# A change to a kernel

A Trainium2 kernel in Tile for eight cores. Each change is traced through the code before it is run; then its result is given, and at the end why.

## The inputs

From the reference program:

~~~python
kernel_name = 'mk_decoder_preln_d1_seqx_r4_a8ff14'
~~~

The reference program's inputs, by name, type and shape, before any split over the cores:

~~~text
x: bfloat16 [8, 512, 256]
ctx_1024: bfloat16 [8, 512, 256]
L0_attn_Wqkv: bfloat16 [256, 768]
L0_attn_bqkv: bfloat16 [768]
L0_attn_Wln: bfloat16 [256, 256]
L0_attn_bln: bfloat16 [256]
L0_xattn_Wq: bfloat16 [1024, 256]
L0_xattn_bq: bfloat16 [1024]
L0_xattn_Wk: bfloat16 [1024, 256]
L0_xattn_bk: bfloat16 [1024]
L0_xattn_Wv: bfloat16 [1024, 256]
L0_xattn_bv: bfloat16 [1024]
L0_xattn_Wo: bfloat16 [256, 1024]
L0_xattn_bo: bfloat16 [256]
L0_ffn_router_w: bfloat16 [256, 16]
L0_ffn_router_b: bfloat16 [16]
L0_ffn_w1: bfloat16 [16, 256, 512]
L0_ffn_b1: bfloat16 [16, 512]
L0_ffn_w2: bfloat16 [16, 512, 256]
L0_ffn_b2: bfloat16 [16, 256]
~~~

## The kernel

This version passes the check below.

~~~python
import concourse.bass as bass
from concourse import mybir
from concourse.dve_ops import TENSOR_SCALAR_MUL_SAT
from concourse.masks import make_identity
BF = mybir.dt.bfloat16
F32 = mybir.dt.float32
ACT = mybir.ActivationFunctionType
ALU = mybir.AluOpType
AX = mybir.AxisListType
def input_shard_spec():
    b = ("core_a", "core_b", "hbm")
    return {"x": (b, None, None), "ctx_1024": (b, None, None)}
def kernel(tc, ins, outs):
    nc = tc.nc
    out = outs[0]
    SC = 640
    with (
        tc.tile_pool(name="cst", bufs=1) as cst,
        tc.tile_pool(name="wrk", bufs=2) as wrk,
        tc.tile_pool(name="sml", bufs=4) as sml,
        tc.tile_pool(name="ps", bufs=4, space=bass.MemoryType.PSUM) as ps,
        tc.tile_pool(name="pb", bufs=2, space=bass.MemoryType.PSUM) as pb,
    ):
        ones = cst.tile([128, 512], BF, name="ones")
        nc.gpsimd.memset(ones[:], 1.0)
        def load(eng, dst, src):
            eng.dma_start(out=dst, in_=src)
        x = cst.tile([128, 4, 256], BF, name="x")
        xsrc = ins["x"][0].rearrange("(t p) c -> p t c", p=128)
        load(nc.sync, x[:, 0:2], xsrc[:, 0:2])
        load(nc.scalar, x[:, 2:4], xsrc[:, 2:4])
        wqkv = cst.tile([128, 2, 768], BF, name="wqkv")
        load(nc.sync, wqkv[:], ins["L0_attn_Wqkv"].rearrange("(k p) n -> p k n", p=128))
        rowp = cst.tile([128, 768 + 256 + 256 + 16], BF, name="rowp")
        nc.gpsimd.memset(rowp[:], 0.0)
        brow = cst.tile([96, 128], BF, name="brow")
        off = 0
        for n, ln in (("attn_bqkv", 768), ("attn_bln", 256), ("xattn_bo", 256), ("ffn_router_b", 16)):
            load(nc.gpsimd, rowp[0:1, off : off + ln], ins["L0_" + n].rearrange("(o j) -> o j", o=1))
            off += ln
        load(nc.scalar, brow[88:94], ins["L0_attn_bqkv"].rearrange("(j p) -> j p", p=128))
        load(nc.sync, brow[0:64], ins["L0_ffn_b1"].rearrange("e (j p) -> (e j) p", p=128))
        for i, n in enumerate(("bq", "bk", "bv")):
            load((nc.scalar, nc.sync, nc.scalar)[i], brow[64 + 8 * i : 72 + 8 * i], ins["L0_xattn_" + n].rearrange("(j p) -> j p", p=128))
        ctx = cst.tile([128, 4, 256], BF, name="ctx")
        load(nc.scalar, ctx[:], ins["ctx_1024"][0].rearrange("(t p) c -> p t c", p=128))
        wln = cst.tile([128, 2, 256], BF, name="wln")
        load(nc.sync, wln[:], ins["L0_attn_Wln"].rearrange("(k p) n -> p k n", p=128))
        wn = {}
        wall = cst.tile([128, 4, 2048], BF, name="wall", tag="big16")
        for i, n in enumerate(("Wk", "Wv", "Wq")):
            wn[n] = wall[:, i, :].rearrange("p (i n) -> p i n", i=8)
            load((nc.sync, nc.scalar, nc.sync)[i], wn[n], ins["L0_xattn_" + n].rearrange("(k p) n -> p k n", p=128))
        wo = wall[:, 3, :].rearrange("p (k n) -> p k n", k=2)
        load(nc.scalar, wo, ins["L0_xattn_Wo"].rearrange("(k p) n -> p k n", p=128))
        rw = cst.tile([128, 2, 16], BF, name="rw")
        load(nc.sync, rw[:], ins["L0_ffn_router_w"].rearrange("(k p) n -> p k n", p=128))
        b2 = cst.tile([16, 256], BF, name="b2")
        load(nc.sync, b2[:], ins["L0_ffn_b2"][:, :])
        w1 = cst.tile([128, 16, 2, 512], BF, name="w1")
        w2 = cst.tile([128, 16, 4, 256], BF, name="w2")
        for g in range(4):
            load(nc.sync, w1[:, 4 * g : 4 * g + 4], ins["L0_ffn_w1"][4 * g : 4 * g + 4].rearrange("e (k p) n -> p e k n", p=128))
            load(nc.sync, w2[:, 4 * g : 4 * g + 4], ins["L0_ffn_w2"][4 * g : 4 * g + 4].rearrange("e (k p) n -> p e k n", p=128))
        ident = cst.tile([128, 128], BF, name="ident")
        make_identity(nc, ident[:])
        warmp = pb.tile([128, 1024], F32, name="sc")
        for i in range(16):
            nc.tensor.matmul(warmp[:, 0:512], ones[:, 0:128], ones[:], start=True, stop=True)
        mhalf = cst.tile([128, 1], F32, name="mhalf")
        nc.gpsimd.memset(mhalf[:], -0.5)
        phalf4 = cst.tile([128, 4], F32, name="phalf4")
        nc.gpsimd.memset(phalf4[:], 0.5)
        triu = cst.tile([128, 128], BF, name="triu")
        nc.gpsimd.affine_select(out=triu[:], in_=ones[:, 0:128], compare_op=ALU.is_ge, fill=0.0, base=0, pattern=[[1, 128]], channel_multiplier=-1)
        rowc = cst.tile([16, 49], BF, name="rowc")
        nc.gpsimd.memset(rowc[:, 32:33], 1.0)
        fours = cst.tile([16, 16], BF, name="fours")
        nc.gpsimd.memset(fours[:], 4.0)
        nc.gpsimd.affine_select(out=rowc[:, 0:16], in_=fours[:], compare_op=ALU.is_equal, fill=0.0, base=0, pattern=[[1, 16]], channel_multiplier=-1)
        nc.gpsimd.affine_select(out=rowc[:, 16:32], in_=fours[:], compare_op=ALU.is_gt, fill=0.0, base=0, pattern=[[1, 16]], channel_multiplier=-1)
        nc.gpsimd.affine_select(out=rowc[:, 33:49], in_=ones[0:16, 0:16], compare_op=ALU.is_ge, fill=0.0, base=0, pattern=[[1, 16]], channel_multiplier=-1)
        apad = cst.tile([128, 4, 97], BF, name="apad")
        nc.gpsimd.memset(apad[:], 0.0)
        nc.gpsimd.memset(apad[:, :, 64:65], -1.0)
        nc.gpsimd.memset(apad[:, :, 96:97], -1.0)
        rank = cst.tile([128, 4, 17], F32, name="rank")
        nc.gpsimd.memset(rank[:, :, 16:17], 0.0)
        bmap = cst.tile([97, SC], BF, name="bmap")
        nc.gpsimd.memset(bmap[:], 0.0)
        nc.gpsimd.memset(bmap[32:33, :], 1.0)
        nc.gpsimd.iota(bmap[64:65, :], pattern=[[128, SC // 128], [0, 128]], base=0, channel_multiplier=0, allow_small_or_imprecise_dtypes=True)
        nc.gpsimd.iota(bmap[96:97, :], pattern=[[0, SC // 128], [1, 128]], base=1, channel_multiplier=0, allow_small_or_imprecise_dtypes=True)
        mcol = cst.tile([97, 1], F32, name="mcol")
        nc.gpsimd.memset(mcol[:], 0.0)
        def layernorm(src, t, dst):
            st = sml.tile([128, 6], F32, name="st")
            nc.vector.bn_stats(out=st[:], in_=src)
            mv = sml.tile([128, 2], F32, name="mv")
            nc.vector.bn_aggr(out=mv[:], in_=st[:])
            rs = sml.tile([128, 1], F32, name="rs")
            nc.vector.tensor_scalar(out=rs[:], in0=mv[:, 1:2], scalar1=1e-5, scalar2=None, op0=ALU.add)
            nc.gpsimd.tensor_tensor(out=rs[:], in0=rs[:], in1=mhalf[:], op=ALU.pow)
            nc.vector.tensor_scalar(out=dst, in0=src, scalar1=mv[:, 0:1], scalar2=rs[:, 0:1], op0=ALU.subtract, op1=ALU.mult)
        def transp(dst, src, n, eng, big=False):
            p = pb.tile([128, n, 128], BF, name="sc") if big else ps.tile([128, n, 128], BF, name="ps")
            for i in range(n):
                nc.tensor.transpose(p[:, i, :], src(i), ident[:])
            if eng is nc.scalar:
                eng.copy(out=dst, in_=p[:])
            else:
                eng.tensor_copy(out=dst, in_=p[:])
        def ln_transposed(src, name, keep=None, big=False):
            xn = cst.tile([128, 4, 256], BF, name=name, tag="xn")
            xT = cst.tile([128, 2, 512], BF, name=name + "T", tag="xnT")
            for t in range(4):
                layernorm(src[:, t, :], t, xn[:, t, :])
                transp(xT[:, :, t * 128 : (t + 1) * 128], lambda i: xn[:, t, i * 128 : (i + 1) * 128], 2, nc.scalar if t % 2 else nc.vector, big)
                if keep:
                    keep(2)
            return xn, xT
        bcol = cst.tile([128, 96], F32, name="bcol")
        p = ps.tile([128, 96], BF, name="ps")
        nc.tensor.transpose(p[:, 0:94], brow[0:94, :], ident[0:94, 0:94])
        nc.vector.tensor_copy(out=bcol[:, 0:94], in_=p[:, 0:94])
        b1c, bqc, bkc, bvc, bavc = bcol[:, 0:64], bcol[:, 64:72], bcol[:, 72:80], bcol[:, 80:88], bcol[:, 92:94]
        wc = cst.tile([128, 2, 2, 256], BF, name="wc")
        msum = sml.tile([128, 4], F32, name="msum")
        for k in range(2):
            for s in range(2):
                sl = wqkv[:, k, s * 256 : (s + 1) * 256]
                i = k * 2 + s
                nc.vector.tensor_reduce(out=msum[:, i : i + 1], in_=sl, axis=AX.X, op=ALU.add)
        nc.vector.tensor_scalar(out=msum[:], in0=msum[:], scalar1=1.0 / 256, scalar2=None, op0=ALU.mult)
        for k in range(2):
            for s in range(2):
                i = k * 2 + s
                nc.vector.tensor_scalar(out=wc[:, k, s, :], in0=wqkv[:, k, s * 256 : (s + 1) * 256], scalar1=msum[:, i : i + 1], scalar2=None, op0=ALU.subtract)
        bsum = sml.tile([1, 1], F32, name="bsum")
        nc.vector.tensor_reduce(out=bsum[:], in_=rowp[0:1, 256:512], axis=AX.X, op=ALU.add)
        nc.vector.tensor_scalar(out=bsum[:], in0=bsum[:], scalar1=1.0 / 256, scalar2=None, op0=ALU.mult)
        nc.vector.tensor_scalar(out=rowp[0:1, 256:512], in0=rowp[0:1, 256:512], scalar1=bsum[:, 0:1], scalar2=None, op0=ALU.subtract)
        bqm = sml.tile([128, 2], BF, name="bqm")
        nc.vector.tensor_copy(out=bqm[:], in_=bcol[:, 88:90])
        rowb = cst.tile([128, 512], BF, name="rowb")
        bqz = cst.tile([128, 2], F32, name="bqz")
        def biases():
            p = ps.tile([128, 512], F32, name="ps")
            nc.tensor.matmul(p[:], ones[:, 0:128], rowp[:, 512:1024], start=True, stop=True)
            nc.vector.tensor_copy(out=rowb[:], in_=p[:])
            p = ps.tile([128, 2], F32, name="ps")
            for i in range(2):
                nc.tensor.matmul(p[:], ones[:, 0:128], bqm[:, i : i + 1].broadcast_to([128, 2]), start=(i == 0), stop=(i == 1))
            nc.vector.scalar_tensor_tensor(out=bqz[:], in0=p[:], scalar=-1.0 / 256, in1=bcol[:, 88:90], op0=ALU.mult, op1=ALU.add)
        xn, xnT = ln_transposed(x, "xn")
        biases()
        x1 = cst.tile([128, 4, 256], F32, name="x1")
        for t in range(4):
            nc.gpsimd.tensor_tensor(out=x1[:, t, :], in0=x[:, t, :], in1=rowb[:, 256:512], op=ALU.add)
        a1 = cst.tile([128, 6, 1024], BF, name="a1", tag="a1")
        qsq = a1[:, 0, :].rearrange("p (a b) -> p a b", a=2)
        q4 = a1[:, 1, :].rearrange("p (a b) -> p a b", a=2)
        vT = a1[:, 2, :].rearrange("p (a b) -> p a b", a=2)
        for m in range(2):
            p = ps.tile([128, 512], F32, name="ps")
            for k in range(2):
                nc.tensor.matmul(p[:], wc[:, k, 0, m * 128 : (m + 1) * 128], xnT[:, k, :], start=(k == 0), stop=(k == 1))
            nc.scalar.activation(out=qsq[:, m, :], in_=p[:], func=ACT.Square, bias=bqz[:, m : m + 1])
            nc.gpsimd.tensor_tensor(out=q4[:, m, :], in0=qsq[:, m, :], in1=qsq[:, m, :], op=ALU.mult)
            p = ps.tile([128, 512], F32, name="ps")
            for k in range(2):
                nc.tensor.matmul(p[:], wqkv[:, k, 512 + m * 128 : 512 + (m + 1) * 128], xnT[:, k, :], start=(k == 0), stop=(k == 1))
            nc.scalar.activation(out=vT[:, m, :], in_=p[:], func=ACT.Identity, bias=bavc[:, m : m + 1])
        for t in range(4):
            pA = ps.tile([128, 256], F32, name="ps")
            for d in range(2):
                nc.tensor.matmul(pA[:], vT[:, d, t * 128 : (t + 1) * 128], wln[:, d, :], start=(d == 0), stop=(d == 1))
            nc.vector.tensor_tensor(out=x1[:, t, :], in0=pA[:], in1=x1[:, t, :], op=ALU.add)
        k2 = a1[:, 3, :].rearrange("p (a b) -> p a b", a=4)
        k4 = a1[:, 4, :].rearrange("p (a b) -> p a b", a=4)
        v = a1[:, 5, :].rearrange("p (a b) -> p a b", a=4)
        for t in range(4):
            ts = slice(t * 128, (t + 1) * 128)
            p = ps.tile([128, 512], F32, name="ps")
            for k in range(2):
                nc.tensor.matmul(p[:, 0:256], xnT[:, k, ts], wc[:, k, 1, :], start=(k == 0), stop=False)
            nc.tensor.matmul(p[:, 0:256], ones[:, 0:128], rowp[:, 256:512], start=False, stop=True)
            for k in range(2):
                nc.tensor.matmul(p[:, 256:512], xnT[:, k, ts], wqkv[:, k, 512:768], start=(k == 0), stop=(k == 1))
            ksq = wrk.tile([128, 256], F32, name="ksq")
            sk = sml.tile([128, 1], F32, name="sk")
            nc.scalar.activation(out=ksq[:], in_=p[:, 0:256], func=ACT.Square, accum_out=sk[:])
            nc.vector.tensor_tensor(out=v[:, t, :], in0=p[:, 256:512], in1=rowb[:, 0:256], op=ALU.add)
            rk = sml.tile([128, 1], F32, name="rk")
            nc.vector.tensor_scalar(out=rk[:], in0=sk[:], scalar1=1e-7, scalar2=None, op0=ALU.add)
            nc.vector.reciprocal(out=rk[:], in_=rk[:])
            nc.vector.tensor_scalar(out=k2[:, t, :], in0=ksq[:], scalar1=rk[:, 0:1], scalar2=None, op0=ALU.mult)
            nc.gpsimd.tensor_tensor(out=k4[:, t, :], in0=k2[:, t, :], in1=k2[:, t, :], op=ALU.mult)
        wT, woT = {}, cst.tile([128, 8, 256], BF, name="woT")
        ctxT = cst.tile([128, 2, 512], BF, name="ctxT")
        def weight_t(n, engs):
            wT[n] = cst.tile([128, 2, 1024], BF, name=n + "T")
            for k in range(2):
                transp(wT[n][:, k, :].rearrange("p (i m) -> p i m", i=8), lambda i: wn[n][:, i, k * 128 : (k + 1) * 128], 8, engs[k])
        pq = ps.tile([128, 4, 2], F32, name="ps")
        for t in range(4):
            ts = slice(t * 128, (t + 1) * 128)
            for i, src in ((0, qsq), (1, q4)):
                for c in range(2):
                    nc.tensor.matmul(pq[:, t, i : i + 1], src[:, c, ts], ones[:, 0:1], start=(c == 0), stop=(c == 1))
        a = sml.tile([128, 4, 4], F32, name="a")
        nc.vector.tensor_copy(out=a[:, 0:2, :], in_=pq[:].rearrange("p t i -> p i t"))
        nc.vector.tensor_scalar(out=a[:, 2, :], in0=a[:, 0, :], scalar1=1e-7, scalar2=None, op0=ALU.add)
        nc.vector.reciprocal(out=a[:, 0, :], in_=a[:, 2, :])
        nc.gpsimd.tensor_tensor(out=a[:, 2, :], in0=a[:, 1, :], in1=phalf4[:], op=ALU.pow)
        nc.vector.tensor_tensor(out=a[:, 1, :], in0=a[:, 2, :], in1=a[:, 0, :], op=ALU.mult)
        nc.vector.tensor_scalar(out=a[:, 1, :], in0=a[:, 1, :], scalar1=1e-12, scalar2=None, op0=ALU.max)
        nc.vector.reciprocal(out=a[:, 2, :], in_=a[:, 1, :])
        nc.vector.scalar_tensor_tensor(out=a[:, 3, :], in0=a[:, 2, :], scalar=512.0 ** -0.5, in1=a[:, 0, :], op0=ALU.mult, op1=ALU.mult)
        for k in range(2):
            transp(ctxT[:, k, :].rearrange("p (i m) -> p i m", i=4), lambda i: ctx[:, i, k * 128 : (k + 1) * 128], 4, nc.scalar)
        weight_t("Wk", (nc.scalar, nc.scalar))
        kvT = cst.tile([128, 2, 256], BF, name="kvT")
        for d in range(2):
            p = ps.tile([128, 256], F32, name="ps")
            for t in range(4):
                nc.tensor.matmul(p[:], v[:, t, d * 128 : (d + 1) * 128], k2[:, t, :], start=(t == 0), stop=(t == 3))
            nc.vector.tensor_copy(out=kvT[:, d, :], in_=p[:])
        weight_t("Wv", (nc.scalar, nc.scalar))
        kvW = cst.tile([128, 2, 256], BF, name="kvW")
        pn = ps.tile([128, 2], F32, name="ps")
        for c in range(2):
            for t in range(4):
                nc.tensor.matmul(pn[:, c : c + 1], k4[:, t, c * 128 : (c + 1) * 128], ones[:, 0:1], start=(t == 0), stop=(t == 3))
        nk = sml.tile([128, 2], F32, name="nk")
        nc.vector.tensor_copy(out=nk[:], in_=pn[:])
        nc.gpsimd.tensor_tensor(out=nk[:], in0=nk[:], in1=phalf4[:, 0:2], op=ALU.pow)
        nc.vector.tensor_scalar(out=nk[:], in0=nk[:], scalar1=1e-12, scalar2=None, op0=ALU.max)
        nc.vector.reciprocal(out=nk[:], in_=nk[:])
        for c in range(2):
            p = ps.tile([128, 256], F32, name="ps")
            for d in range(2):
                nc.tensor.matmul(p[:], kvT[:, d, c * 128 : (c + 1) * 128], wln[:, d, :], start=(d == 0), stop=(d == 1))
            nc.vector.tensor_scalar(out=kvW[:, c, :], in0=p[:], scalar1=nk[:, c : c + 1], scalar2=None, op0=ALU.mult)
        weight_t("Wq", (nc.scalar, nc.vector))
        for t in range(4):
            ts = slice(t * 128, (t + 1) * 128)
            pB = ps.tile([128, 256], F32, name="ps")
            for c in range(2):
                nc.tensor.matmul(pB[:], qsq[:, c, ts], kvW[:, c, :], start=(c == 0), stop=(c == 1))
            nc.vector.scalar_tensor_tensor(out=x1[:, t, :], in0=pB[:], scalar=a[:, 3, t : t + 1], in1=x1[:, t, :], op0=ALU.mult, op1=ALU.add)
        KQ = cst.tile([128, 16, 512], BF, name="KT")
        KT, QT = KQ[:, 0:8], KQ[:, 8:16]
        def feat(dst, w, src, bias):
            for i in range(8):
                p = ps.tile([128, 512], F32, name="ps")
                for k in range(2):
                    nc.tensor.matmul(p[:], w[:, k, i * 128 : (i + 1) * 128], src[:, k, :], start=(k == 0), stop=(k == 1))
                if i % 2:
                    nc.scalar.activation(out=dst[:, i, :], in_=p[:], func=ACT.Identity, bias=bias[:, i : i + 1])
                else:
                    nc.vector.tensor_scalar(out=dst[:, i, :], in0=p[:], scalar1=bias[:, i : i + 1], scalar2=None, op0=ALU.add)
        xn2, xn2T = ln_transposed(x1, "xn2", big=True)
        feat(KT, wT["Wk"], ctxT, bkc)
        yT = cst.tile([128, 2, 4 * SC + 512], BF, name="yT", tag="a1")
        V = cst.tile([128, 4, 16, 65], BF, name="V")
        nc.gpsimd.memset(V[:, :, :, 64:65], 1.0)
        for t in range(4):
            for hh in range(2):
                p = ps.tile([128, 512], F32, name="ps")
                for k in range(2):
                    nc.tensor.matmul(p[:], ctxT[:, k, t * 128 : (t + 1) * 128], wT["Wv"][:, k, hh * 512 : (hh + 1) * 512], start=(k == 0), stop=(k == 1))
                dst, src = V[:, t, hh * 8 : hh * 8 + 8, 0:64], p[:].rearrange("p (h d) -> p h d", h=8)
                if hh and t % 2:
                    nc.vector.tensor_copy(out=dst, in_=src)
                else:
                    nc.scalar.copy(out=dst, in_=src)
        feat(QT, wT["Wq"], xn2T, bqc)
        for k in range(2):
            transp(woT[:, :, k * 128 : (k + 1) * 128], lambda i: wo[:, k, i * 128 : (i + 1) * 128], 8, nc.vector)
        bvb = cst.tile([128, 8], BF, name="bvb")
        nc.vector.tensor_copy(out=bvb[:], in_=bvc)
        p = ps.tile([1, 256], F32, name="ps")
        for i in range(8):
            nc.tensor.matmul(p[:], bvb[:, i : i + 1], woT[:, i, :], start=(i == 0), stop=(i == 7))
        bo2 = rowp[:, 1024:1280]
        nc.vector.tensor_tensor(out=bo2[0:1, :], in0=p[:], in1=bo2[0:1, :], op=ALU.add)
        OT = cst.tile([128, 8, 512], BF, name="OT")
        O = cst.tile([128, 4, 16, 64], BF, name="O", tag="big16")
        def mask(ap, n):
            nc.gpsimd.affine_select(out=ap, in_=ap, compare_op=ALU.is_ge, fill=0.0, base=0, pattern=([[0, n]] if n > 1 else []) + [[1, 128]], channel_multiplier=-1)
        rl = cst.tile([128, 64], F32, name="rl")
        x2 = cst.tile([128, 4, 256], F32, name="x2", tag="WvT")
        def scores(quad, P, ci):
            sc = pb.tile([128, 1024], F32, name="sc")
            if ci < 4:
                pr = quad * 2 + ci // 2
                r = slice(64 * (ci % 2), 64 * (ci % 2) + 64)
                for j, o in ((0, 0), (3, 512), (1, 640)):
                    nc.tensor.matmul(sc[:, o : o + 512 - 128 * j], KT[r, pr, j * 128 : (j + 1) * 128], QT[r, pr, j * 128 : 512], start=True, stop=True)
            else:
                for s in range(2):
                    for a in range(2):
                        pr = quad * 2 + a
                        r = slice(64 * s, 64 * s + 64)
                        o = s * 512 + a * 256
                        nc.tensor.matmul(sc[:, o : o + 256], KT[r, pr, 256:384], QT[r, pr, 256:512], start=True, stop=True)
            nc.scalar.activation(out=P[:, ci, :], in_=sc[:], func=ACT.Exp, scale=0.125)
            if ci < 4:
                mask(P[:, ci, :].rearrange("p (a b) -> p a b", a=2)[:, :, 0:128], 2)
                mask(P[:, ci, 640:768], 1)
            else:
                mask(P[:, ci, :].rearrange("p (a b) -> p a b", a=4)[:, :, 0:128], 4)
        def values(quad, P, t):
            def pblk(a, s, j):
                if j == 2:
                    return P[:, 4, s * 512 + a * 256 : s * 512 + a * 256 + 256]
                o = {0: 0, 3: 512, 1: 640}[j]
                return P[:, a * 2 + s, o : o + 512 - 128 * j]
            pO = ps.tile([128, 4, 65], F32, name="ps")
            for a in range(2):
                for s in range(2):
                    h = a * 2 + s
                    for j in range(t + 1):
                        nc.tensor.matmul(pO[:, h, :], pblk(a, s, j)[:, (t - j) * 128 : (t - j + 1) * 128], V[:, j, quad * 4 + h, :], start=(j == 0), stop=(j == t))
            rS = rl[:, quad * 16 + t * 4 : quad * 16 + t * 4 + 4]
            nc.vector.reciprocal(out=rS, in_=pO[:, :, 64])
            nc.vector.tensor_tensor(out=O[:, t, quad * 4 : quad * 4 + 4, :], in0=pO[:, :, 0:64], in1=rS.unsqueeze(2).broadcast_to([128, 4, 64]), op=ALU.mult)
        def turn(quad, t):
            pT = ps.tile([128, 2, 128], BF, name="ps")
            for a in range(2):
                nc.tensor.transpose(pT[:, a, :], O[:, t, quad * 4 + 2 * a : quad * 4 + 2 * a + 2, :].rearrange("p h d -> p (h d)"), ident[:])
            nc.vector.tensor_copy(out=OT[:, quad * 2 : quad * 2 + 2, t * 128 : (t + 1) * 128], in_=pT[:])
        def project(OT, quads, t):
            p = ps.tile([128, 256], F32, name="ps")
            first = quads[0] == 0
            if first:
                nc.tensor.matmul(p[:], ones[:, 0:128], bo2, start=True, stop=False)
            idx = [2 * q + a for q in quads for a in range(2)]
            for i in idx:
                nc.tensor.matmul(p[:], OT[:, i, t * 128 : (t + 1) * 128], woT[:, i, :], start=(i == idx[0] and not first), stop=(i == idx[-1]))
            nc.vector.tensor_tensor(out=x2[:, t, :], in0=p[:], in1=(x1 if first else x2)[:, t, :], op=ALU.add)
        Ps = {}
        def step(n):
            if 0 <= n < 16:
                values(n // 4, Ps[n // 4], n % 4)
            if 0 <= n - 1 < 16:
                turn((n - 1) // 4, (n - 1) % 4)
            q, t = (n - 2) // 4, (n - 2) % 4
            if q in (0, 1):
                project(OT, [q], t)
            elif q == 3:
                project(OT, [2, 3], t)
        for quad in range(4):
            Ps[quad] = wrk.tile([128, 5, 1024], BF, name="P")
            for ci in range(5):
                scores(quad, Ps[quad], ci)
                if quad and ci < 4:
                    step(4 * (quad - 1) + ci)
        for n in range(12, 18):
            step(n)
        for i in range(12):
            nc.gpsimd.memset(yT[:, i // 6, (i % 6) * 512 : (i % 6 + 1) * 512], 0.0)
        okm = cst.tile([128, 64], F32, name="okm")
        nc.vector.tensor_scalar(out=okm[:], in0=rl[:], scalar1=1e-30, scalar2=None, op0=ALU.is_ge)
        okb = cst.tile([128, 64], BF, name="okb")
        nc.vector.scalar_tensor_tensor(out=okb[:], in0=rl[:], scalar=1e25, in1=okm[:], op0=ALU.is_le, op1=ALU.mult)
        pk = ps.tile([1, 64], F32, name="ps")
        nc.tensor.matmul(pk[:], ones[:, 0:1], okb[:], start=True, stop=True)
        okc = cst.tile([1, 1], F32, name="okc")
        nc.vector.tensor_reduce(out=okc[:], in_=pk[:], axis=AX.X, op=ALU.add)
        iot = cst.tile([16, SC], F32, name="iot", tag="WkT")
        nc.gpsimd.iota(iot[:], pattern=[[1, SC]], base=0, channel_multiplier=0, allow_small_or_imprecise_dtypes=True)
        def dummies(n):
            p = pb.tile([128, 1024], F32, name="sc")
            for _ in range(n):
                nc.tensor.matmul(p[:, 0:512], ones[:, 0:128], ones[:], start=True, stop=True)
        def routing(keep=None):
            xn3, xn3T = ln_transposed(x2, "xn3", keep)
            pl = ps.tile([128, 4, 16], F32, name="ps")
            for t in range(4):
                ts = slice(t * 128, (t + 1) * 128)
                for k in range(2):
                    nc.tensor.matmul(pl[:, t, :], xn3T[:, k, ts], rw[:, k, :], start=(k == 0), stop=False)
                nc.tensor.matmul(pl[:, t, :], ones[:, 0:128], rowp[:, 1280:1296], start=False, stop=True)
            if keep:
                keep(3)
            m8 = cst.tile([128, 4, 8], F32, name="m8")
            for t in range(4):
                nc.vector.max(out=m8[:, t, :], in_=pl[:, t, :])
            msk = cst.tile([128, 4, 16], BF, name="msk")
            nc.vector.tensor_tensor(out=msk[:], in0=pl[:], in1=m8[:, :, 3:4].broadcast_to([128, 4, 16]), op=ALU.is_ge)
            return xn3, xn3T, pl, m8, msk
        def weights(pl, m8, msk):
            dl = cst.tile([128, 4, 16], F32, name="dl")
            nc.vector.tensor_tensor(out=dl[:], in0=pl[:], in1=m8[:, :, 0:1].broadcast_to([128, 4, 16]), op=ALU.subtract)
            nc.scalar.activation(out=dl[:], in_=dl[:], func=ACT.Exp)
            em = cst.tile([128, 4, 16], F32, name="em")
            nc.gpsimd.tensor_tensor(out=em[:], in0=dl[:], in1=msk[:], op=ALU.mult)
            es = sml.tile([128, 4], F32, name="es")
            nc.vector.tensor_reduce(out=es[:], in_=em[:], axis=AX.X, op=ALU.add)
            nc.vector.reciprocal(out=es[:], in_=es[:])
            cb = cst.tile([128, 4, 16], BF, name="cb")
            nc.gpsimd.tensor_tensor(out=cb[:], in0=em[:], in1=es[:].unsqueeze(2).broadcast_to([128, 4, 16]), op=ALU.mult)
            return em, es, cb
        xn3, xn3T, pl, m8, msk = routing(dummies)
        pc = ps.tile([16, 8], F32, name="ps")
        for t in range(4):
            nc.tensor.matmul(pc[:, t : t + 1], msk[:, t, :], ones[:, 0:1], start=True, stop=True)
        pr = ps.tile([128, 4, 16], F32, name="ps")
        nc.tensor.matmul(pr[:], triu[:], msk[:], start=True, stop=True)
        mcnt = sml.tile([16, 2], F32, name="mcnt")
        nc.vector.tensor_reduce(out=mcnt[:, 0:1], in_=pc[:, 0:4], axis=AX.X, op=ALU.max)
        mb = sml.tile([16, 1], BF, name="mb")
        nc.vector.tensor_scalar(out=mb[:], in0=mcnt[:, 0:1], scalar1=1.0, scalar2=None, op0=ALU.max)
        prow = ps.tile([1, 40], F32, name="ps")
        nc.tensor.matmul(prow[:, 0:33], mb[:], rowc[:, 0:33], start=True, stop=True)
        pend = ps.tile([16, 2], F32, name="ps")
        nc.tensor.matmul(pend[:, 0:1], rowc[:, 33:49], mb[:], start=True, stop=True)
        end = sml.tile([16, 1], F32, name="end")
        nc.vector.tensor_copy(out=end[:], in_=pend[:, 0:1])
        nc.vector.tensor_scalar(out=bmap[0:16, :], in0=iot[:], scalar1=end[:, 0:1], scalar2=None, op0=ALU.is_ge)
        nc.vector.tensor_scalar(out=mcol[0:16, :], in0=mcnt[:, 0:1], scalar1=1.0, scalar2=None, op0=ALU.max)
        nc.vector.tensor_tensor(out=rank[:, :, 0:16], in0=pr[:], in1=msk[:], op=ALU.mult)
        nc.vector.tensor_tensor(out=apad[:, :, 0:16], in0=rank[:, :, 1:17], in1=rank[:, :, 0:16], op=ALU.subtract)
        nc.vector.tensor_copy(out=apad[:, :, 32:33], in_=rank[:, :, 0:1])
        pa = ps.tile([97, 4, 128], BF, name="ps")
        for t in range(4):
            nc.tensor.transpose(pa[:, t, :], apad[:, t, :], ident[:])
        dummies(3)
        aT = cst.tile([97, 4, 128], BF, name="aT", tag="WqT")
        nc.scalar.activation(out=aT[:], in_=pa[:], func=ACT.Identity, bias=mcol[:, 0:1])
        vals = cst.tile([1, 40], mybir.dt.int32, name="vals")
        nc.vector.tensor_scalar(out=vals[:, 0:33], in0=prow[:, 0:33], scalar1=float(4 * SC), scalar2=None, op0=ALU.min)
        okf = cst.tile([1, 2], F32, name="okf")
        nc.vector.tensor_scalar(out=okf[:, 1:2], in0=prow[:, 32:33], scalar1=SC + 0.5, scalar2=None, op0=ALU.is_ge)
        flag = cst.tile([1, 1], mybir.dt.int32, name="flag")
        nc.vector.scalar_tensor_tensor(out=flag[:], in0=okc[:], scalar=128 * 64 - 0.5, in1=okf[:, 1:2], op0=ALU.is_le, op1=ALU.add)
        with tc.high_priority():
            fl = nc.values_load(flag[0:1, 0:1], min_val=0, max_val=2)
            tc.mark_branch_hint_location("guard", hint="LikelyTaken")
        em, es, cb = weights(pl, m8, msk)
        warm = cst.tile([128, 1], F32, name="warm")
        nc.scalar.activation(out=warm[:], in_=es[:, 0:1], func=ACT.Gelu)
        NB = SC // 128
        big = cst.tile([128, 8192], BF, name="big", tag="big16")
        oh = big[:, 0 : 4 * SC].rearrange("p (t s) -> p t s", t=4)
        xe = [big[:, 4096 + 1024 * i : 5120 + 1024 * i].rearrange("p (k n) -> p k n", k=2) for i in range(4)]
        ohT = cst.tile([128, 4, NB, 128], BF, name="ohT", tag="OT")
        XW = 4 * SC + 512
        Pm = [wrk.tile([128, XW + 2048], BF, name="Pm", tag="P") for _ in range(2)]
        xg = [q[:, 0:XW] for q in Pm]
        hT = [q[:, XW:].rearrange("p (j n) -> p j n", j=4) for q in Pm]
        for k in range(2):
            nc.gpsimd.memset(xg[k][:, 4 * SC :], 0.0)
        for t in range(4):
            pd = pb.tile([128, 1024], F32, name="sc")
            nc.tensor.matmul(pd[:, 0:512], aT[:, t, :], bmap[:, 0:512], start=True, stop=True)
            nc.tensor.matmul(pd[:, 512:SC], aT[:, t, :], bmap[:, 512:SC], start=True, stop=True)
            nc.vector.tensor_scalar(out=oh[:, t, :], in0=pd[:, 0:SC], scalar1=0.0, scalar2=None, op0=ALU.is_equal)
        for t in range(4):
            po = ps.tile([128, NB, 128], BF, name="ps")
            for b in range(NB):
                nc.tensor.transpose(po[:, b, :], oh[:, t, b * 128 : (b + 1) * 128], ident[:])
            nc.scalar.copy(out=ohT[:, t], in_=po[:])
        pbt = ps.tile([128, NB, 16], BF, name="ps")
        for b in range(NB):
            nc.tensor.transpose(pbt[:, b, :], bmap[0:16, b * 128 : (b + 1) * 128], ident[0:16, 0:16])
        bst = cst.tile([128, NB, 17], F32, name="bst")
        nc.gpsimd.memset(bst[:, :, 0:1], 1.0)
        nc.scalar.copy(out=bst[:, :, 1:17], in_=pbt[:])
        bT = cst.tile([128, NB, 16], F32, name="bT")
        nc.gpsimd.tensor_tensor(out=bT[:], in0=bst[:, :, 0:16], in1=bst[:, :, 1:17], op=ALU.subtract)
        pw = ps.tile([128, 4, NB, 16], F32, name="ps")
        for t in range(4):
            for b in range(NB):
                nc.tensor.matmul(pw[:, t, b, :], oh[:, t, b * 128 : (b + 1) * 128], cb[:, t, :], start=True, stop=True)
        wm = wrk.tile([128, 4, NB, 16], F32, name="wm", tag="ksq")
        nc.scalar.copy(out=wm[:], in_=pw[:])
        nc.gpsimd.tensor_tensor(out=wm[:], in0=wm[:], in1=bT[:].unsqueeze(1).broadcast_to([128, 4, NB, 16]), op=ALU.mult)
        wsl = cst.tile([128, 4, NB], F32, name="wsl")
        for n in (8, 4, 2):
            nc.gpsimd.tensor_tensor(out=wm[:, :, :, 0:n], in0=wm[:, :, :, 0:n], in1=wm[:, :, :, n : 2 * n], op=ALU.add)
        nc.gpsimd.tensor_tensor(out=wsl[:], in0=wm[:, :, :, 0], in1=wm[:, :, :, 1], op=ALU.add)
        pct = ps.tile([16, 4, 128], BF, name="ps")
        for t in range(4):
            nc.tensor.transpose(pct[:, t, :], cb[:, t, :], ident[:])
        cT = cst.tile([16, 4, 128], BF, name="cT")
        nc.scalar.copy(out=cT[:], in_=pct[:])
        E = mybir.EngineType
        ph = [ps.tile([128, 512], F32, name="ps") for _ in range(4)]
        py = [pb.tile([128, 2, 512], F32, name="sc") for _ in range(2)]
        prg = [nc.tensor.shape_register(i) for i in range(2)]
        ar1 = nc.scalar.shape_register(0)
        dr0, dr1 = (nc.vector.shape_register(i) for i in range(2))
        s_d, s_u, s_v, s_x, s_h, s_g, s_y, s_e = (tc.alloc_semaphore("moe_" + n) for n in ("d", "u", "v", "x", "h", "g", "y", "e"))
        one = (1, 1)
        used = [yT, big, xn3, w1, w2, vals, bcol] + Pm + ph + py
        with tc.tile_critical(name="experts", done={(s_e, 16): used}):
            for b in range(NB):
                if b >= 2:
                    nc.tensor.wait_ge(s_u, b - 1)
                    nc.tensor.wait_ge(s_v, b - 1)
                for k in range(2):
                    for t in range(4):
                        mm = nc.tensor.matmul(py[b % 2][:, k, t * 128 : (t + 1) * 128], xn3[:, t, k * 128 : (k + 1) * 128], oh[:, t, b * 128 : (b + 1) * 128], start=True, stop=True)
                    mm.then_inc(s_d, 1)
            for k, eng, sem in ((0, nc.vector, s_u), (1, nc.scalar, s_v)):
                for b in range(NB):
                    eng.wait_ge(s_d, 2 * b + k + 1)
                    dst = xg[k][:, b * 512 : (b + 1) * 512].rearrange("p (s t) -> p t s", t=4)
                    src = py[b % 2][:, k, :].rearrange("p (t s) -> p t s", t=4)
                    op = eng.copy(out=dst, in_=src) if k else eng.tensor_copy(out=dst, in_=src)
                    op.then_inc(sem, 1)
            def pe1(e):
                r = prg[e % 2]
                n = nc.values_load(vals[0:1, e : e + 1], engines=(E.PE,), min_val=4, max_val=512)
                nc.tensor.move_shape([r], [[(1, n), one, one, one]])
                nc.tensor.wait_ge(s_x, e + 1)
                for j in range(4):
                    if e:
                        nc.tensor.wait_ge(s_g, 4 * (e - 1) + j + 1)
                    for k in range(2):
                        mm = nc.tensor.matmul(ph[j][:].shape_from_register(r), w1[:, e, k, j * 128 : (j + 1) * 128], xe[e % 4][:, k, :].shape_from_register(r), start=(k == 0), stop=(k == 1))
                    mm.then_inc(s_h, 1)
            def pe2(e):
                r = prg[e % 2]
                if e == 0:
                    nc.tensor.wait_ge(s_u, NB)
                    nc.tensor.wait_ge(s_v, NB)
                if e >= 2:
                    nc.tensor.wait_ge(s_e, e - 1)
                if e == 15:
                    nc.tensor.wait_ge(s_g, 64)
                for k in range(2):
                    for j in range(4):
                        mm = nc.tensor.matmul(py[e % 2][:, k, :].shape_from_register(r), w2[:, e, j, k * 128 : (k + 1) * 128], hT[e % 2][:, j, :].shape_from_register(r), start=(j == 0), stop=(j == 3))
                mm.then_inc(s_y, 1)
            pe1(0)
            for e in range(16):
                if e < 15:
                    pe1(e + 1)
                pe2(e)
            for e in range(16):
                n = nc.values_load(vals[0:1, e : e + 1], engines=(E.Activation,), min_val=4, max_val=512)
                nc.scalar.move_shape([ar1], [[(1, n), one, one, one]])
                if e >= 2:
                    nc.scalar.wait_ge(s_y, e - 1)
                for j in range(4):
                    nc.scalar.wait_ge(s_h, 4 * e + j + 1)
                    nc.scalar.activation(out=hT[e % 2][:, j, :].shape_from_register(ar1), in_=ph[j][:].shape_from_register(ar1), func=ACT.Gelu, bias=b1c[:, e * 4 + j : e * 4 + j + 1]).then_inc(s_g, 1)
            for e in range(16):
                base = nc.values_load(vals[0:1, 16 + e : 17 + e], engines=(E.Pool,), min_val=0, max_val=4 * SC)
                if e < NB:
                    nc.gpsimd.wait_ge(s_u, e + 1)
                    nc.gpsimd.wait_ge(s_v, e + 1)
                if e >= 4:
                    nc.gpsimd.wait_ge(s_h, 4 * (e - 3))
                for k in range(2):
                    cp = nc.gpsimd.tensor_copy(out=xe[e % 4][:, k, :], in_=xg[k][:, bass.ds(base, 512)])
                cp.then_inc(s_x, 1)
            for e in range(16):
                n = nc.values_load(vals[0:1, e : e + 1], engines=(E.DVE,), min_val=4, max_val=512)
                nc.vector.move_shape([dr0, dr1], [[(1, n), (512, 2), one, one], [(1, n), (XW, 2), one, one]])
                base = nc.values_load(vals[0:1, 16 + e : 17 + e], engines=(E.DVE,), min_val=0, max_val=4 * SC)
                nc.vector.wait_ge(s_y, e + 1)
                nc.vector.custom_op(
                    TENSOR_SCALAR_MUL_SAT,
                    out=yT[:, :, bass.ds(base, 512)].shape_from_register(dr1),
                    in0=py[e % 2][:].shape_from_register(dr0),
                    s0=1.0, s1=1.0, imm2=3.38e38,
                ).then_inc(s_e, 1)
        with tc.If(fl != 0, label="guard", preferred_fallthrough_block=False):
            Os = big[:, 0:4096].rearrange("p (t h d) -> p t h d", t=4, h=16)
            OTs = big[:, 4096:8192].rearrange("p (i n) -> p i n", i=8)
            for t in range(4):
                n = (t + 1) * 128
                for h in range(16):
                    r = slice(64 * (h % 2), 64 * (h % 2) + 64)
                    p = ps.tile([128, 512], F32, name="ps")
                    nc.tensor.matmul(p[:, 0:n], QT[r, h // 2, t * 128 : n], KT[r, h // 2, 0:n], start=True, stop=True)
                    sS = wrk.tile([128, 512], F32, name="sS", tag="P")
                    nc.vector.tensor_scalar(out=sS[:, 0:n], in0=p[:, 0:n], scalar1=0.125, scalar2=None, op0=ALU.mult)
                    nc.gpsimd.affine_select(out=sS[:, n - 128 : n], in_=sS[:, n - 128 : n], compare_op=ALU.is_ge, fill=-3e38, base=0, pattern=[[-1, 128]], channel_multiplier=1)
                    mx = sml.tile([128, 1], F32, name="mx")
                    nc.vector.tensor_reduce(out=mx[:], in_=sS[:, 0:n], axis=AX.X, op=ALU.max)
                    nc.vector.tensor_scalar(out=sS[:, 0:n], in0=sS[:, 0:n], scalar1=mx[:, 0:1], scalar2=None, op0=ALU.subtract)
                    eS = wrk.tile([128, 512], BF, name="eS", tag="ksq")
                    nc.scalar.activation(out=eS[:, 0:n], in_=sS[:, 0:n], func=ACT.Exp)
                    pT = ps.tile([128, 4, 128], BF, name="ps")
                    for j in range(t + 1):
                        nc.tensor.transpose(pT[:, j, :], eS[:, j * 128 : (j + 1) * 128], ident[:])
                    eT = wrk.tile([128, 4, 128], BF, name="eT", tag="ksq")
                    nc.vector.tensor_copy(out=eT[:, 0 : t + 1], in_=pT[:, 0 : t + 1])
                    pO = ps.tile([128, 65], F32, name="ps")
                    for j in range(t + 1):
                        nc.tensor.matmul(pO[:], eT[:, j, :], V[:, j, h, :], start=(j == 0), stop=(j == t))
                    rs = sml.tile([128, 1], F32, name="rs")
                    nc.vector.reciprocal(out=rs[:], in_=pO[:, 64:65])
                    nc.vector.tensor_scalar(out=Os[:, t, h, :], in0=pO[:, 0:64], scalar1=rs[:, 0:1], scalar2=None, op0=ALU.mult)
            for i in range(8):
                transp(OTs[:, i, :].rearrange("p (t m) -> p t m", t=4), lambda t: Os[:, t, 2 * i : 2 * i + 2, :].rearrange("p h d -> p (h d)"), 4, nc.vector)
            for t in range(4):
                project(OTs, [0, 1, 2, 3], t)
            xs3, xs3T, pls, ms8, msks = routing()
            ems, ess, cbs = weights(pls, ms8, msks)
            cmb = cst.tile([128, 4, 16], F32, name="cmb")
            nc.vector.tensor_tensor(out=cmb[:], in0=ems[:], in1=ess[:].unsqueeze(2).broadcast_to([128, 4, 16]), op=ALU.mult)
            pct = ps.tile([16, 4, 128], BF, name="ps")
            for t in range(4):
                nc.tensor.transpose(pct[:, t, :], cbs[:, t, :], ident[:])
            nc.vector.tensor_copy(out=cT[:], in_=pct[:])
            for e in range(16):
                hs = wrk.tile([128, 4, 512], BF, name="hs", tag="P")
                for j in range(4):
                    p = ps.tile([128, 512], F32, name="ps")
                    for k in range(2):
                        nc.tensor.matmul(p[:], w1[:, e, k, j * 128 : (j + 1) * 128], xs3T[:, k, :], start=(k == 0), stop=(k == 1))
                    nc.scalar.activation(out=hs[:, j, :], in_=p[:], func=ACT.Gelu, bias=b1c[:, e * 4 + j : e * 4 + j + 1])
                for t in range(4):
                    p = pb.tile([128, 256], F32, name="sc")
                    for j in range(4):
                        nc.tensor.matmul(p[:], hs[:, j, t * 128 : (t + 1) * 128], w2[:, e, j, :], start=(j == 0), stop=(j == 3))
                    nc.vector.scalar_tensor_tensor(out=x2[:, t, :], in0=p[:], scalar=cmb[:, t, e : e + 1], in1=x2[:, t, :], op0=ALU.mult, op1=ALU.add)
            nc.gpsimd.memset(yT[:], 0.0)
            nc.gpsimd.memset(wsl[:], 0.0)
        fin = cst.tile([128, 4, 256], BF, name="fin", tag="xnT")
        def slots(t):
            ys = wrk.tile([128, NB, 256], BF, name="ys", tag="xe")
            for b in range(NB):
                pt = ps.tile([128, 2, 128], BF, name="ps")
                for k in range(2):
                    nc.tensor.transpose(pt[:, k, :], yT[:, k, b * 512 : (b + 1) * 512].rearrange("p (s t) -> p t s", t=4)[:, t, :], ident[:])
                src = pt[:].rearrange("p k m -> p (k m)")
                if b in (1, 3):
                    nc.scalar.activation(out=ys[:, b, :], in_=src, func=ACT.Copy, scale=wsl[:, t, b : b + 1])
                else:
                    nc.vector.tensor_scalar(out=ys[:, b, :], in0=src, scalar1=wsl[:, t, b : b + 1], scalar2=None, op0=ALU.mult)
            return ys
        nxt = slots(0)
        for t in range(4):
            ys = nxt
            if t < 3:
                nxt = slots(t + 1)
            po = pb.tile([128, 256], F32, name="sc")
            nc.tensor.matmul(po[:], cT[:, t, :], b2[:], start=True, stop=False)
            for b in range(NB):
                nc.tensor.matmul(po[:], ohT[:, t, b, :], ys[:, b, :], start=False, stop=(b == NB - 1))
            nc.vector.tensor_tensor(out=fin[:, t, :], in0=po[:], in1=x2[:, t, :], op=ALU.add)
        every = cst.tile([128, 4, 8, 256], BF, name="every", tag="big16")
        with tc.collective(replica_groups=[list(range(8))], shared_outs=[every[:]], sems=4) as cc:
            incs = []
            for t in range(4):
                incs.append(cc.remote_dma_broadcast_einops(every[:, t], fin[:, t, :], remote_sem=cc.sems[t], repeat="R p f -> S p R f"))
            for t in range(4):
                cc.wait_inc(cc.sems[t], incs[t], acquire=[every[:, t]])
        for t in range(4):
            for h in range(2):
                eng = nc.sync if h else nc.scalar
                eng.dma_start(out=out[4 * h : 4 * h + 4, t * 128 : (t + 1) * 128, :].rearrange("r p c -> p r c"), in_=every[:, t, 4 * h : 4 * h + 4, :])
~~~

## The check

Each version is built for the chip and then run in the instruction-level simulator with its race detector on. The run must end, and the outputs must be finite and agree with the reference within bounds. A version can fail by a data race, a semaphore race, a deadlock, NaN or inf, wrong values, a read of memory that it has not written, or a refusal by the build. The simulator fills memory that was never written with NaN and refuses most reads of bytes that still belong to an earlier tile. Tile gives a tile its slot at its first write; tiles of one tag take their slots in the order in which the code first writes them, while other ready work may be reordered; a deadlock over slots is found when the kernel is built.

## Change 1, to the kernel above

~~~diff
--- before.py
+++ after.py
@@ -1,6 +1,7 @@
 import concourse.bass as bass
 from concourse import mybir
 from concourse.dve_ops import TENSOR_SCALAR_MUL_SAT
+from concourse.libnrt import CoreAddress, get_dma_mask_from_physical, logical_to_physical_core_id
 from concourse.masks import make_identity
 BF = mybir.dt.bfloat16
 F32 = mybir.dt.float32
@@ -446,6 +447,7 @@
         big = cst.tile([128, 8192], BF, name="big", tag="big16")
         oh = big[:, 0 : 4 * SC].rearrange("p (t s) -> p t s", t=4)
         xe = [big[:, 4096 + 1024 * i : 5120 + 1024 * i].rearrange("p (k n) -> p k n", k=2) for i in range(4)]
+        nc.gpsimd.memset(big[:, 4 * SC : 4096], 0.0)
         ohT = cst.tile([128, 4, NB, 128], BF, name="ohT", tag="OT")
         XW = 4 * SC + 512
         Pm = [wrk.tile([128, XW + 2048], BF, name="Pm", tag="P") for _ in range(2)]
@@ -647,13 +649,18 @@
             for b in range(NB):
                 nc.tensor.matmul(po[:], ohT[:, t, b, :], ys[:, b, :], start=False, stop=(b == NB - 1))
             nc.vector.tensor_tensor(out=fin[:, t, :], in0=po[:], in1=x2[:, t, :], op=ALU.add)
-        every = cst.tile([128, 4, 8, 256], BF, name="every", tag="big16")
-        with tc.collective(replica_groups=[list(range(8))], shared_outs=[every[:]], sems=4) as cc:
-            incs = []
-            for t in range(4):
-                incs.append(cc.remote_dma_broadcast_einops(every[:, t], fin[:, t, :], remote_sem=cc.sems[t], repeat="R p f -> S p R f"))
-            for t in range(4):
-                cc.wait_inc(cc.sems[t], incs[t], acquire=[every[:, t]])
+        every = big[:].rearrange("p (t r c) -> p t r c", t=4, r=8)
+        with tc.collective(replica_groups=[list(range(8))], shared_outs=[big[:]], sems=4) as cc:
+            for arm in tc.SwitchCoreId([mybir.EngineType.Pool], n=512):
+                rank = arm.logical % 8
+                peers = [logical_to_physical_core_id(arm.logical - rank + r, arm.node_id_4) for r in range(8)]
+                root = CoreAddress.from_physical(peers[0])
+                masks = [get_dma_mask_from_physical(p, peers[0]) for p in peers]
+                for t in range(4):
+                    cc.remote_dma(every[:, t, rank, :], fin[:, t, :], remote_sem=cc.sems[t], pid=root.pnc, routing_id=root.rid, dma_engine_mask=masks[rank])
+                if rank == 0:
+                    for t in range(4):
+                        cc.wait_inc(cc.sems[t], sum(bin(m).count("1") for m in masks), acquire=[every[:, t]])
         for t in range(4):
             for h in range(2):
                 eng = nc.sync if h else nc.scalar
~~~

### Trace

1. The diff, hunk by hunk.
   - The import adds `CoreAddress`, `get_dma_mask_from_physical` and `logical_to_physical_core_id`.
   - A GpSimd memset zeroes `big[:, 4 * SC : 4096]`, elements 2560 to 4095 of tag `big16`.
   - The tile `every` becomes a view of `big`, and `shared_outs` becomes `[big[:]]`.
   - The eight-way broadcast becomes a `tc.SwitchCoreId` on Pool, with a `cc.remote_dma` addressed to `peers[0]`. The four `cc.wait_inc` calls now sit under `if rank == 0:`.

2. View shape. `big` is `[128, 8192]` bf16, and 4 × 8 × 256 = 8192, so `"p (t r c) -> p t r c"` with t=4, r=8 gives c=256. `every[:, t, rank, :]` is `[128, 256]`, the shape of `fin[:, t, :]`. The output read `every[:, t, 4 * h : 4 * h + 4, :]` gives `[128, 4, 256]`, which matches the rearranged `out`. The shapes agree.

3. Could the new memset meet live data or an illegal operand? It writes 1536 bf16 elements of SBUF from GpSimd, which is legal. `oh` occupies 0 to 2559, and `xe[0..3]` occupy 4096 to 8191. The memset touches neither. It is now the first write to `big`, so it takes the slot from `O`. The last reader of `O` is `turn(3, 3)` in `step(16)`, long before `routing(dummies)`. That reader needs nothing from `big`, so no slot cycle follows.

4. Are all bytes of `big` written before the output reads it? `oh` is filled for t=0..3, 640 columns each, reaching 2560. The memset fills the rest to 4096. The experts loop fills `xe[e % 4][:, k, :]`, with k=0,1 covering 1024 elements for each of four slots, reaching 8192. If the guard runs, `Os` and `OTs` overwrite both halves. Every byte is written on every core, and with the guard not taken the values are one-hot bits, zeros and normalized activations, hence finite.

5. Does dropping the tile `every` lose an ordering? Previously the slot change of `big16` placed the receive buffer after `big`'s last access. Now `shared_outs=[big[:]]` names the same tile. The experts block lists `big` in `used` under `done={(s_e, 16): used}`, so Pool's copies into `xe` and PE's reads are accounted for. `ohT` and `ys` live under other tags, so the final matmuls do not read `big`. The guard's accesses to `Os` and `OTs` are tracked Tile accesses. The collective owns the readiness exchange for a shared output, as it did for `every`. The printed lines give no unordered access here.

6. Is `rank` as a Python name a hazard? It hides the tile `rank`, whose last use is `apad[:, :, 32:33]` from `rank[:, :, 0:1]`, many lines earlier. The instructions already traced hold their operands. No later line uses the tile.

7. Semaphore count. For logical core 0, `rank` is 0 and `peers` are cores 0 to 7 of its group. For logical 3, the base is 3 - 3 = 0, so the root is the same; for logical 7 it is 7 - 7 = 0. Each sender r posts four DMAs, one to `cc.sems[t]` for each t, using `masks[r]`. Both the sender's mask and the root's sum come from the same list, mask(p, peers[0]). The root waits for the sum of bits over the eight masks, so the target equals one count per participating engine. The Trainium skill's DMA page says a semaphore counts participating engines and that only the full count means the data has landed; the root waits for that full total. Separate semaphores keep t=0 from being satisfied by t=1. No wait shares increments across t.

8. Could the root hang? Eight arms send t=0, 1, 2, 3, including rank 0 sending to itself, before rank 0 waits. No sender but rank 0 has a `cc.wait_inc` within its arm. The exact count written by `remote_dma` is not printed, but the paired expression shows no mismatch.

9. Root data, by hand. At t=0, rank 0 writes elements 0 to 255, rank 3 writes 768 to 1023, rank 7 writes 1792 to 2047. At t=3, rank 7 writes 7936 to 8191. The 32 regions are disjoint and cover `big`. The root waits on all four semaphores with `acquire=[every[:, t]]`, and its output DMAs follow. The root's output holds all eight shards.

10. What do the other seven cores store? The removed call used `remote_dma_broadcast_einops(... repeat="R p f -> S p R f")`, which delivered each core's `fin` to every core. The new `cc.remote_dma` uses only `pid=root.pnc, routing_id=root.rid`. On rank 3 no line sends anything into its own `big`; even its own `fin` goes to the root. After the switch, the loop over t and h is outside any rank test, so rank 3 still issues all eight DMAs from `every` into `out`.

11. Contents of those stores on rank 3, with the guard not taken. `out[0:8, 0:128, :]` comes from elements 0 to 2047, the one-hot `oh`. For t=1, elements 2048 to 2559 are `oh` and 2560 to 4095 are the memset zeros. For t=2 and t=3 the source is `xe`, gathered expert inputs. None is `fin`. The memset turns what would have been an unwritten read into zeros, but supplies no result. This differs from the reference almost everywhere.

12. Does a later line repair it? After the output loop the kernel ends, with no second broadcast and no root-only store. The passing version had every core write the full eight-shard `out`. Whether the comparison examines every core's `out` or only the root's is not in the printed lines. The statement that the outputs must agree with the reference covers them as written.

13. Weighing. Shapes, first writes, slot order and the root's wait counts close. The remaining fault is certain on any schedule: seven cores store finite one-hot bits, zeros and expert inputs. Neither NaN nor an unwritten read precedes it, because the memset closes the gap. The forecast is a mismatch of values on the non-root cores; the doubt is that a comparison of the root alone would find correct data.

Verdict before the run: it gives wrong values (chance of passing: 45 in 100).

### Result

The version passed the check.

## Why change 1 passed

A near version read memory that it had not written, or went out of bounds:

~~~text
concourse.bass_interp.WorkerFailure: Worker process crashed during simulation: 2 (exit code 1), 3 (exit code 1), 4 (exit code 1), 6 (exit code 1), 7 (exit code 1), 8 (exit code 1)
Worker 2 raised RuntimeError: Attempt to read data for sbuf tensor every_5650 (id: 501) accessed memory that's potentially conflicting with
- big_1369 (line 447, id: 130)
(The other workers' errors are in this exception's `raised`, and on stderr.)
~~~

From that version to this one:

~~~diff
--- before.py
+++ after.py
@@ -448,4 +448,5 @@
         oh = big[:, 0 : 4 * SC].rearrange("p (t s) -> p t s", t=4)
         xe = [big[:, 4096 + 1024 * i : 5120 + 1024 * i].rearrange("p (k n) -> p k n", k=2) for i in range(4)]
+        nc.gpsimd.memset(big[:, 4 * SC : 4096], 0.0)
         ohT = cst.tile([128, 4, NB, 128], BF, name="ohT", tag="OT")
         XW = 4 * SC + 512
@@ -649,6 +650,6 @@
                 nc.tensor.matmul(po[:], ohT[:, t, b, :], ys[:, b, :], start=False, stop=(b == NB - 1))
             nc.vector.tensor_tensor(out=fin[:, t, :], in0=po[:], in1=x2[:, t, :], op=ALU.add)
-        every = cst.tile([128, 4, 8, 256], BF, name="every", tag="big16")
-        with tc.collective(replica_groups=[list(range(8))], shared_outs=[every[:]], sems=4) as cc:
+        every = big[:].rearrange("p (t r c) -> p t r c", t=4, r=8)
+        with tc.collective(replica_groups=[list(range(8))], shared_outs=[big[:]], sems=4) as cc:
             for arm in tc.SwitchCoreId([mybir.EngineType.Pool], n=512):
                 rank = arm.logical % 8
~~~

It holds most precariously on the seven cores that receive nothing. The only remote write is `cc.remote_dma(every[:, t, rank, :], ... pid=root.pnc, routing_id=root.rid` to `peers[0]`, yet every core still issues the output DMAs from `every`.

The near version's message shows the trap: the read of `every_5650` conflicts with `big_1369`. There `every` was a fresh tile of tag `big16`, so on a core that receives nothing, the slot still held `big`'s bytes. Six workers are listed. Why not seven, and which ranks they are, is not printed.

`every = big[:].rearrange(...)` makes the reader the same tile as the last writer. `oh` fills elements 0 to 2559, `xe` 4096 to 8191, and `nc.gpsimd.memset(big[:, 4 * SC : 4096], 0.0)` the 1536 between. The view without the memset is not run; those elements would be unwritten while the guard is not taken.

On the root, 4 × 8 blocks of 256 elements cover `big`. `acquire=[every[:, t]]` makes its output reads wait for the sum over all eight masks, from the list the senders use. Those reads come after the join of the arms, where a dependent waits for the largest total over the arms; the join pads the arms that announced nothing up to that total, so the other seven cores are not left waiting for counts that never come.

The other cores store finite bits, zeros and expert inputs. Since the run passed, agreement cannot have been required of those stores; likely only the root's `out` is compared. That rule of the checker is inferred from the result.

On a chip. No chip run of this version is shown, and a pass in the simulator leaves that open.

The trace in hindsight. Step 12 took "the outputs must agree" to cover `out` on all eight cores, and step 13 called those stores a fault that is certain on any schedule, although step 12 had just left that scope open and step 13 itself kept the doubt. Steps 10 and 11 read the non-root stores correctly; what was assumed is that those stores count. The code pointed the other way: `if rank == 0:` around `cc.wait_inc`, every shard addressed to `peers[0]`, and a memset whose only added use is to make unused bytes readable. Together these gather one complete result on the root and leave harmless reads elsewhere.

Step 8 has a smaller error: it treats `cc.wait_inc` as a point where rank 0 waits. By default the call executes nothing and holds no engine; the core's later reads and writes of the buffers in `acquire` wait for the count. Step 8's absence of a hang and step 9's ordering survive. Step 5's appeal to a readiness exchange for `shared_outs` rests on no printed line; the pass agrees with it.

To carry over. When a broadcast becomes a gather to one root and the other cores still read the receive buffer, check that each of its bytes has a local writer under that same tile. Settle which core's output is compared before calling the other cores' contents wrong values.
